# A change to a kernel

A Trainium2 kernel in Tile for eight cores. Each change is traced through the code before it is run; then its result is given, and at the end why.

## The inputs

From the reference program:

~~~python
kernel_name = 'mk_seq_postln_d1_jaxref_r4_01a5a1'
~~~

The reference program's inputs, by name, type and shape, before any split over the cores:

~~~text
L0_attn_x: bfloat16 [8, 512, 256]
L0_attn_Wkqv: bfloat16 [4, 256, 768]
L0_attn_Wm1: bfloat16 [4, 256, 512]
L0_attn_bm1: bfloat16 [4, 512]
L0_attn_Wm2: bfloat16 [4, 256, 256]
L0_attn_bm2: bfloat16 [4, 256]
L0_attn_gn_g: bfloat16 [4, 256]
L0_attn_gn_b: bfloat16 [4, 256]
L0_attn_Wf1: bfloat16 [4, 256, 512]
L0_attn_bf1: bfloat16 [4, 512]
L0_attn_Wf2: bfloat16 [4, 512, 256]
L0_attn_bf2: bfloat16 [4, 256]
L0_attn_ln_g: bfloat16 [4, 256]
L0_attn_ln_b: bfloat16 [4, 256]
L0_ffn_Wr: bfloat16 [256, 8]
L0_ffn_br: bfloat16 [8]
L0_ffn_W1: bfloat16 [8, 256, 1024]
L0_ffn_b1: bfloat16 [8, 1024]
L0_ffn_W2: bfloat16 [8, 1024, 256]
L0_ffn_b2: bfloat16 [8, 256]
~~~

## The kernel

This version passes the check below.

~~~python
import numpy as np
import concourse.bass as bass
from concourse import mybir
BF = mybir.dt.bfloat16
F32 = mybir.dt.float32
HF = mybir.dt.float16
I32 = mybir.dt.int32
ALU = mybir.AluOpType
ACTF = mybir.ActivationFunctionType
AX = mybir.AxisListType
L, T, D = 4, 512, 256
E, F = 8, 1024
H = 256
QM, QA, QB, QK = 1597263007.0, -3.2380736180447443, 4.713306446460327, 6.127038652446029
QC = QK ** -0.5
def input_shard_spec():
    return {"L0_attn_x": (("core_a", "core_b", "hbm"), None, None)}
def kernel(tc, ins, outs):
    nc = tc.nc
    out = outs[0]
    PE, ACT, DVE, POOL, SP = nc.tensor, nc.scalar, nc.vector, nc.gpsimd, nc.sync
    x_in = ins["L0_attn_x"]
    W1, W2, Wr = ins["L0_ffn_W1"], ins["L0_ffn_W2"], ins["L0_ffn_Wr"]
    rn_np = np.ascontiguousarray((1.0 + np.sqrt(np.arange(T, dtype=np.float32))).astype(np.float32).reshape(4, 128).T)
    rn_dram = nc.inline_tensor(rn_np, name="rn_tab")
    kt_np = np.zeros((1, 3, 2, 8), dtype=np.float32)
    kt_np[0, 0] = 1.0 / np.arange(1, 9, dtype=np.float32)
    kt_np[0, 1] = -kt_np[0, 0]
    kt_np[0, 2] = 1.0
    kt_np[0, 2, :, 0] = 0.0
    k_dram = nc.inline_tensor(kt_np.reshape(1, 48), name="k_tab")
    with (
        tc.sbuf_pool(name="const", bufs=1) as const,
        tc.sbuf_pool(name="wts", bufs=1) as wts,
        tc.sbuf_pool(name="act", bufs=2) as act,
        tc.sbuf_pool(name="small", bufs=4) as small,
        tc.psum_pool(name="ps", bufs=1) as psp,
    ):
        def psA(shape, dtype=F32):
            return psp.tile(shape, dtype, tag="pa", name="pa", bufs=4)
        def psB(shape, dtype=F32):
            return psp.tile(shape, dtype, tag="pb", name="pb", bufs=4)
        def rsqrt(vk, n, neg=False):
            z, w, t, r = (small.tile([128, n], F32, name=f"rq{i}_{n}") for i in range(4))
            DVE.tensor_scalar(z[:].bitcast(I32), vk.bitcast(I32), -0.5, QM - 2.0 ** 31 if neg else QM, op0=ALU.mult, op1=ALU.add)
            if n == 1:
                DVE.scalar_tensor_tensor(w[:], in0=z[:], scalar=z[:, 0:1], in1=vk, op0=ALU.mult, op1=ALU.mult)
            else:
                DVE.tensor_mul(w[:], z[:], z[:])
                DVE.tensor_mul(w[:], w[:], vk)
            DVE.scalar_tensor_tensor(t[:], in0=w[:], scalar=QA, in1=w[:], op0=ALU.add, op1=ALU.mult)
            i = DVE.scalar_tensor_tensor(r[:], in0=t[:], scalar=QB, in1=z[:], op0=ALU.add, op1=ALU.mult)
            return r, i
        def order(later, earlier):
            tc.add_manual_dep(later.ins, earlier.ins.name, mybir.DependencyInfo(mybir.DependencyClass.NoSync, mybir.DependencyReason.DATA), reason="order")
        pe_order = tc.manual_schedule(engines={mybir.EngineType.PE})
        identf = const.tile([128, 128], F32, name="identf")
        POOL.memset(identf[:], 1.0)
        POOL.affine_select(out=identf[:], in_=identf[:], compare_op=ALU.is_equal, fill=0.0, base=0, pattern=[[-1, 128]], channel_multiplier=1)
        ident = const.tile([128, 128], BF, name="ident")
        DVE.tensor_copy(ident[:], identf[:])
        identh = const.tile([128, 128], HF, name="identh")
        DVE.tensor_copy(identh[:], identf[:])
        mask2 = const.tile([128, H], F32, name="mask2")
        POOL.memset(mask2[:], 1.0)
        for b in (0, 128):
            POOL.affine_select(out=mask2[:, b:b + 128], in_=mask2[:, b:b + 128], compare_op=ALU.is_ge, fill=0.0, base=0, pattern=[[1, 128]], channel_multiplier=-1)
        epsc = const.tile([128, 2], F32, name="epsc")
        DVE.memset(epsc[:, 0:1], 0.0)
        DVE.memset(epsc[:, 1:2], 1e-5)
        ones = const.tile([128, 1], HF, name="ones")
        DVE.memset(ones[:], 1.0)
        onesp = const.tile([128, 128], F32, name="onesp")
        DVE.memset(onesp[:], 1.0 / 128.0)
        junk = const.tile([128, 512], BF, name="junk")
        DVE.memset(junk[:], 0.0)
        def warm(n, behind=None, pool=psA):
            p = pool([128, 512])
            for _ in range(n):
                i = PE.matmul(p[:], lhsT=junk[:, 0:128], rhs=junk[:], start=True, stop=True, skip_group_check=True)
                if behind is not None:
                    order(i, behind)
        x0N = const.tile([128, 4, D], BF, name="x0N")
        wsb = {}
        def loadw(name, key, l, cols, kc, eng=SP):
            t = wts.tile([128, kc, cols], BF, name=f"{key}_{l}")
            eng.dma_start(out=t[:], in_=ins["L0_attn_" + name][l].rearrange("(c p) n -> p c n", p=128))
            wsb[key, l] = t
        SP.dma_start(out=x0N[:, 0:2, :], in_=x_in[0, 0:H].rearrange("(c p) d -> p c d", p=128))
        loadw("Wkqv", "kqv", 0, 768, 2)
        SP.dma_start(out=x0N[:, 2:4, :], in_=x_in[0, H:T].rearrange("(c p) d -> p c d", p=128))
        names = [("L0_attn_bm1", 16), ("L0_attn_bm2", 8), ("L0_attn_gn_g", 8), ("L0_attn_gn_b", 8),
                 ("L0_attn_bf1", 16), ("L0_attn_bf2", 8), ("L0_attn_ln_g", 8), ("L0_attn_ln_b", 8)]
        rowsA = const.tile([80, 128], BF, name="rowsA")
        off = {}
        o = 0
        for n, r in names:
            off[n] = o
            o += r
        o = 0
        loadw("Wm1", "m1", 0, 512, 2)
        loadw("Wm2", "m2", 0, 256, 2)
        loadw("Wf1", "f1", 0, 512, 2)
        loadw("Wf2", "f2", 0, 256, 4)
        for i, (n, r) in enumerate(names):
            (POOL if i % 2 else SP).dma_start(out=rowsA[o:o + r, :], in_=ins[n].rearrange("l (c p) -> (l c) p", p=128))
            o += r
        rn = const.tile([128, 4], F32, name="rn")
        POOL.dma_start(out=rn[:], in_=rn_dram[:])
        lgr = const.tile([128, L, D], BF, name="lgr")
        lbr = const.tile([128, L, D], BF, name="lbr")
        POOL.dma_start(out=lgr[:].rearrange("p l d -> p (l d)"), in_=ins["L0_attn_ln_g"].rearrange("(o l) d -> o (l d)", o=1).partition_broadcast(128))
        POOL.dma_start(out=lbr[:].rearrange("p l d -> p (l d)"), in_=ins["L0_attn_ln_b"].rearrange("(o l) d -> o (l d)", o=1).partition_broadcast(128))
        lg3, lb3 = lgr[:, 3, :], lbr[:, 3, :]
        rowsB = const.tile([64, 128], BF, name="rowsB")
        for l in range(1, L):
            loadw("Wkqv", "kqv", l, 768, 2)
            loadw("Wm1", "m1", l, 512, 2)
            loadw("Wm2", "m2", l, 256, 2)
            loadw("Wf1", "f1", l, 512, 2)
            loadw("Wf2", "f2", l, 256, 4)
        ktab = const.tile([128, 3, 2, 8], F32, name="ktab")
        br_bc = const.tile([128, E], BF, name="br_bc")
        wr_sb = const.tile([128, 2, E], BF, name="wr_sb")
        b2_sb = const.tile([E, D], BF, name="b2_sb")
        SP.dma_start(out=rowsB[:], in_=ins["L0_ffn_b1"].rearrange("e (c p) -> (e c) p", p=128))
        SP.dma_start(out=ktab[:].rearrange("p a t k -> p (a t k)"), in_=k_dram[:].partition_broadcast(128))
        SP.dma_start(out=br_bc[:], in_=ins["L0_ffn_br"].rearrange("(o e) -> o e", o=1).partition_broadcast(128))
        SP.dma_start(out=wr_sb[:], in_=Wr.rearrange("(c p) e -> p c e", p=128))
        SP.dma_start(out=b2_sb[:], in_=ins["L0_ffn_b2"][:, :])
        w1_sb, w2_sb = [], []
        for e in range(E):
            t = wts.tile([128, 2, F], BF, name=f"w1_{e}")
            SP.dma_start(out=t[:], in_=W1[e].rearrange("(c p) n -> p c n", p=128))
            w1_sb.append(t)
            t = wts.tile([128, F // 128, D], BF, name=f"w2_{e}")
            SP.dma_start(out=t[:], in_=W2[e].rearrange("(c p) n -> p c n", p=128))
            w2_sb.append(t)
        pe_order.__enter__()
        ACT.preload_act_table(ACTF.Silu)
        warm(4)
        x0T = [const.tile([128, 2, H], HF, name=f"x0T{h}") for h in range(2)]
        for h in range(2):
            p = psA([128, 2, H], BF)
            for c in range(2):
                for t in range(2):
                    PE.transpose(p[:, c, t * 128:(t + 1) * 128], x0N[:, 2 * h + t, c * 128:(c + 1) * 128], ident[:])
            DVE.tensor_copy(x0T[h][:], p[:])
        cols = const.tile([128, 80], F32, name="cols")
        gbf = const.tile([128, 8], F32, name="gbf")
        bf2b = const.tile([128, 8], BF, name="bf2b")
        bm2b = const.tile([128, 8], BF, name="bm2b")
        gnc = const.tile([128, 8], F32, name="gnc")
        def columns():
            pb = psA([128, 128], BF)
            PE.transpose(pb[:, 0:80], rowsA[:], ident[0:80, 0:80])
            DVE.tensor_copy(cols[:], pb[:, 0:80])
            DVE.tensor_add(gbf[:], grp("L0_attn_gn_b"), grp("L0_attn_bf2"))
            DVE.tensor_copy(bf2b[:], grp("L0_attn_bf2"))
            DVE.tensor_copy(bm2b[:], grp("L0_attn_bm2"))
            DVE.tensor_scalar_mul(gnc[:], grp("L0_attn_gn_g"), QC)
        def col(n, l, c, per=2):
            i = off[n] + l * per + c
            return cols[:, i:i + 1]
        def grp(n, cnt=8):
            return cols[:, off[n]:off[n] + cnt]
        x0c = [const.tile([128, 2, D], HF, name=f"x0c{h}") for h in range(2)]
        x0k = [const.tile([128, 2], F32, name=f"x0k{h}") for h in range(2)]
        lgn = const.tile([128, D], HF, name="lgn")
        POOL.tensor_scalar_mul(lgn[:], lg3, -1.0)
        for h in range(2):
            for t in range(2):
                POOL.tensor_add(x0c[h][:, t, :], x0N[:, 2 * h + t, :], lb3)
        def center_input(h, after):
            s6 = small.tile([128, 2, 6], F32, name="cs6")
            m2 = small.tile([128, 2, 2], F32, name="cm2")
            for t in range(2):
                order(DVE.bn_stats(s6[:, t, :], x0c[h][:, t, :]), after)
                DVE.bn_aggr(m2[:, t, :], s6[:, t, :])
                POOL.tensor_scalar_sub(x0c[h][:, t, :], x0c[h][:, t, :], m2[:, t, 0:1])
            DVE.tensor_scalar(x0k[h][:], m2[:, :, 1], 1e-5, QK, op0=ALU.add, op1=ALU.mult)
        x1N = [const.tile([128, 2, D], HF, name=f"x1N{h}") for h in range(2)]
        x1T = [const.tile([128, 2, H], HF, name=f"x1T{h}") for h in range(2)]
        class Layer:
            def __init__(self, l, xT):
                self.l, self.xT = l, xT
                self.W, self.m1, self.m2, self.f1, self.f2 = (wsb[k, l] for k in ("kqv", "m1", "m2", "f1", "f2"))
                self.kT, self.qT, self.v, self.sd, self.rd, self.rvN, self.rvT, self.u, self.hgb, self.y, self.g, self.nat, self.x = ({} for _ in range(13))
                self.ft, self.ps, self.pm, self.sb, self.pre = {}, {}, {}, {}, []
            def fold_turn(self, parts, pool):
                for i, key in parts:
                    p = pool([128, 2, D], BF)
                    for o in range(2):
                        for c in range(2):
                            PE.transpose(p[:, o, c * 128:(c + 1) * 128], self.W[:, c, i * D + o * 128:i * D + (o + 1) * 128], ident[:])
                    t = act.tile([128, 2, D], BF, name=f"fold{key}", bufs=1)
                    ACT.copy(t[:], p[:])
                    self.ft[key] = t
            def fold_qk(self):
                p = psB([128, 2, D])
                for d in range(2):
                    for o in range(2):
                        PE.matmul(p[:, d, :], lhsT=self.ft["q"][:, o, d * 128:(d + 1) * 128], rhs=self.ft["k"][:, o, :],
                                  start=(o == 0), stop=(o == 1), skip_group_check=True)
                self.A = act.tile([128, 2, D], HF, name="foldA", bufs=2)
                ACT.mul(self.A[:], p[:], 1.0 / 16.0)
            def fold_vm(self):
                ps = []
                for d in range(2):
                    p = psB([128, 2 * D])
                    for o in range(2):
                        PE.matmul(p[:], lhsT=self.ft["v"][:, o, d * 128:(d + 1) * 128], rhs=self.m1[:, o, :], start=(o == 0), stop=(o == 1))
                    ps.append(p)
                self.vm_psum = ps
            def fold_vm_copy(self, after):
                m1 = act.tile([128, 2, 2 * D], HF, name="foldM", bufs=1)
                for d in range(2):
                    order(DVE.tensor_copy(m1[:, d, :], self.vm_psum[d][:]), after)
                self.m1 = m1
            def query(self, h):
                p = [psA([128, H])[:] for _ in range(2)]
                for c in range(2):
                    for m in range(2):
                        PE.matmul(p[m], lhsT=self.A[:, c, m * 128:(m + 1) * 128], rhs=self.xT[h][:, c, :],
                                  start=(c == 0), stop=(c == 1), skip_group_check=True)
                self.qT[h] = act.tile([128, 2, H], HF, name=f"qT{h}", bufs=1)
                ACT.copy(self.qT[h][:, 0, :], p[0])
                if h:
                    self.queried = DVE.tensor_copy(self.qT[h][:, 1, :], p[1])
                else:
                    ACT.copy(self.qT[h][:, 1, :], p[1])
            def values(self, h):
                n = act.tile([128, 2, D], HF, name=f"v{h}", bufs=1)
                if h == 0:
                    for t in range(2):
                        POOL.tensor_mul(n[:, t, :], self.nat_in[h][:, t, :], lgr[:, self.l - 1, :])
                        self.v_done = POOL.tensor_add(n[:, t, :], n[:, t, :], lbr[:, self.l - 1, :])
                else:
                    order(DVE.tensor_mul(n[:], self.nat_in[h][:], lgr[:, self.l - 1:self.l, :].to_broadcast([128, 2, D])), self.after_x)
                    DVE.tensor_add(n[:], n[:], lbr[:, self.l - 1:self.l, :].to_broadcast([128, 2, D]))
                self.v[h] = n
            def kq(self, h):
                for dst, base, nm in ((self.kT, 0, "kT"), (self.qT, 256, "qT")):
                    p = psA([128, 2, H])
                    for m in range(2):
                        for c in range(2):
                            PE.matmul(p[:, m, :], lhsT=self.W[:, c, base + m * 128:base + (m + 1) * 128], rhs=self.xT[h][:, c, :],
                                      start=(c == 0), stop=(c == 1), skip_group_check=True)
                    dst[h] = act.tile([128, 2, H], HF, name=nm + str(h), bufs=1)
                    if base == 0:
                        ACT.copy(dst[h][:], p[:])
                    else:
                        DVE.tensor_scalar_mul(dst[h][:], p[:], 1.0 / 16.0)
            def residual(self, h):
                hg = act.tile([128, 2, H], HF, name=f"hgb{h}", bufs=1)
                for c in range(2):
                    i = POOL.tensor_scalar_add(hg[:, c, :], self.xT[h][:, c, :], gbf[:, self.l * 2 + c:self.l * 2 + c + 1])
                    if self.l:
                        order(i, self.v_done)
                self.hgb[h] = hg
            def score(self, out, hk, j, hq, a, b):
                for c in range(2):
                    PE.matmul(out, lhsT=self.kT[hk][:, c, j * 128:(j + 1) * 128], rhs=self.qT[hq][:, c, a:b],
                              start=(c == 0), stop=(c == 1), skip_group_check=True)
            def diag(self, h):
                p = psA([128, H])
                for j in range(2):
                    self.score(p[:, j * 128:(j + 1) * 128], h, j, h, j * 128, (j + 1) * 128)
                self.sd[h] = act.tile([128, H], HF, name=f"sd{h}", bufs=1)
                DVE.tensor_mul(self.sd[h][:], p[:], mask2[:])
            def below(self, h):
                if h == 0:
                    p = psB([128, 128])
                    self.score(p[:], 0, 0, 0, 128, H)
                    self.sb[0] = act.tile([128, 128], HF, name="sb0", bufs=1)
                    ACT.copy(self.sb[0][:], p[:])
                else:
                    p = psA([128, 384])
                    self.score(p[:, 0:H], 0, 0, 1, 0, H)
                    self.score(p[:, H:384], 1, 0, 1, 128, H)
                    t = act.tile([128, 384], HF, name="sb1", bufs=1)
                    ACT.copy(t[:], p[:])
                    p = psA([128, H])
                    self.score(p[:], 0, 1, 1, 0, H)
                    u = act.tile([128, H], HF, name="so", bufs=1)
                    DVE.tensor_copy(u[:], p[:])
                    self.sb[1] = t[:, H:384]
                    self.so = [t, u]
            def vproj(self, h):
                p = psA([128, 2, D])
                for t in range(2):
                    for c in range(2):
                        PE.matmul(p[:, t, :], lhsT=self.xT[h][:, c, t * 128:(t + 1) * 128], rhs=self.W[:, c, 512:768],
                                  start=(c == 0), stop=(c == 1), skip_group_check=True)
                self.v[h] = act.tile([128, 2, D], HF, name=f"v{h}", bufs=1)
                ACT.copy(self.v[h][:], p[:])
            def blocks(self, h, i):
                own = [(self.v[h][:, i, :], self.sd[h][:, i * 128:(i + 1) * 128])]
                if i == 1:
                    own.append((self.v[h][:, 0, :], self.sb[h]))
                if h == 1:
                    own += [(self.v[0][:, j, :], self.so[j][:, i * 128:(i + 1) * 128]) for j in range(2)]
                return own
            def denom(self, h):
                p = psB([128, 2])
                for i in range(2):
                    bl = self.blocks(h, i)
                    for k, (_, s) in enumerate(bl):
                        PE.matmul(p[:, i:i + 1], lhsT=s, rhs=ones[:], start=(k == 0), stop=(k == len(bl) - 1), skip_group_check=True)
                r = small.tile([128, 2], F32, name=f"rd{h}")
                DVE.tensor_reduce(out=r[:], in_=p[:].unsqueeze(2), axis=AX.X, op=ALU.add, apply_absolute_value=True)
                DVE.tensor_max(r[:], r[:], rn[:, 2 * h:2 * h + 2])
                DVE.reciprocal(r[:], r[:])
                self.rd[h] = r
            def mix(self, h, i):
                if i == 0:
                    self.rvN[h] = act.tile([128, 2, D], HF, name=f"rvN{h}", bufs=1)
                p = psA([128, D])
                bl = self.blocks(h, i)
                for k, (v, s) in enumerate(bl):
                    PE.matmul(p[:], lhsT=s, rhs=v, start=(k == 0), stop=(k == len(bl) - 1), skip_group_check=True)
                return p
            def mix_out(self, h, i, p):
                return (ACT.mul if i else DVE.tensor_scalar_mul)(self.rvN[h][:, i, :], p[:], self.rd[h][:, i:i + 1])
            def turn(self, h):
                p = psA([128, 2, H], HF)
                for c in range(2):
                    for t in range(2):
                        PE.transpose(p[:, c, t * 128:(t + 1) * 128], self.rvN[h][:, t, c * 128:(c + 1) * 128], identh[:])
                t = act.tile([128, 2, H], HF, name=f"rvT{h}", bufs=1)
                order(DVE.tensor_copy(t[:], p[:]), self.mixed)
                self.rvT[h] = t
            def gated(self, h):
                sg = act.tile([128, 2, H], HF, name=f"sg{h}", bufs=1)
                u = act.tile([128, 2, H], HF, name=f"uT{h}", bufs=1)
                for gate in (1, 0):
                    if h == 0:
                        p = [psB([128, H])[:] for _ in range(2)]
                    else:
                        bank = psB([128, 2, H])
                        p = [bank[:, f, :] for f in range(2)]
                    for f in range(2):
                        o0 = gate * 256 + f * 128
                        for c in range(2):
                            PE.matmul(p[f], lhsT=self.m1[:, c, o0:o0 + 128], rhs=self.rvT[h][:, c, :],
                                      start=(c == 0), stop=(c == 1), skip_group_check=True)
                    if gate:
                        for f in range(2):
                            self.silu = ACT.activation(sg[:, f, :], p[f], ACTF.Silu, bias=col("L0_attn_bm1", self.l, 2 + f, 4))
                    else:
                        self.gated_in = p, sg, u
            def gate_mul(self, h):
                p, sg, u = self.gated_in
                for f in range(2):
                    if h == 0 and f == 1:
                        a = act.tile([128, H], HF, name="am1", bufs=1)
                        self.silu = ACT.activation(a[:], p[f], ACTF.Identity, bias=col("L0_attn_bm1", self.l, f, 4))
                        DVE.tensor_mul(u[:, f, :], a[:], sg[:, f, :])
                    else:
                        DVE.scalar_tensor_tensor(u[:, f, :], in0=p[f], scalar=col("L0_attn_bm1", self.l, f, 4), in1=sg[:, f, :], op0=ALU.add, op1=ALU.mult)
                self.u[h] = u
            def pre_norm(self):
                self.pst = psA([128, 2])
                PE.matmul(self.pst[:], lhsT=onesp[:], rhs=epsc[:], start=True, stop=False)
                self.gall = small.tile([128, 4], F32, name="gall")
                POOL.tensor_copy(self.gall[:, 0:2], gnc[:, self.l * 2:self.l * 2 + 2])
            def proj_bias(self, h):
                if h == 1:
                    bank = psA([128, 2, H])
                    pm = [bank[:, m, :] for m in range(2)]
                else:
                    pm = [psA([128, H])[:] for m in range(2)]
                for m in range(2):
                    b = self.l * 2 + m
                    PE.matmul(pm[m], lhsT=ident[:], rhs=bm2b[:, b:b + 1].to_broadcast([128, H]), start=(m == 0 or h == 0), stop=False, skip_group_check=True)
                self.pm[h] = pm
                if h == 1:
                    self.bank = bank
            def proj(self, h):
                pm = self.pm[h]
                if h == 1:
                    self.st = small.tile([128, 3, 6], F32, name="st")
                for c in range(2):
                    for m in range(2):
                        PE.matmul(pm[m], lhsT=self.m2[:, c, m * 128:(m + 1) * 128], rhs=self.u[h][:, c, :],
                                  start=False, stop=(c == 1), skip_group_check=True)
                if h == 1:
                    DVE.bn_stats(self.st[:, 0, :], self.bank[:].rearrange("p m t -> p (m t)"))
                else:
                    for m in range(2):
                        DVE.bn_stats(self.st[:, 1 + m, :], pm[m])
                self.pm[h] = pm
            def ffn_bias(self, after=None):
                self.bfc = const.tile([128, 4], F32, name=f"bfc{self.l}")
                pb = psA([128, 4])
                for f in range(4):
                    for c in range(2):
                        PE.matmul(pb[:, f:f + 1], lhsT=self.f1[:, c, f * 128:(f + 1) * 128], rhs=bf2b[:, self.l * 2 + c:self.l * 2 + c + 1], start=(c == 0), stop=(c == 1), skip_group_check=True)
                o0 = off["L0_attn_bf1"] + self.l * 4
                i = DVE.tensor_sub(self.bfc[:], cols[:, o0:o0 + 4], pb[:])
                if after is not None:
                    order(i, after)
            def ffn_pre(self, i):
                p = psB([128, 2, H])
                for c in range(2):
                    for f in range(2):
                        o0 = (2 * i + f) * 128
                        PE.matmul(p[:, f, :], lhsT=self.f1[:, c, o0:o0 + 128], rhs=self.hgb[0][:, c, :],
                                  start=(c == 0 and f == 0), stop=False, skip_group_check=True)
                self.pre.append(p)
            def stats(self):
                mv = small.tile([128, 2], F32, name="mv")
                DVE.bn_aggr(mv[:], self.st[:].rearrange("p a b -> p (a b)"))
                DVE.scalar_tensor_tensor(mv[:, 1:2], in0=mv[:, 0:1], scalar=mv[:, 0:1], in1=mv[:, 1:2], op0=ALU.mult, op1=ALU.add)
                PE.matmul(self.pst[:], lhsT=onesp[:], rhs=mv[:], start=False, stop=True)
            def norm(self):
                mu, ex = self.pst[:, 0:1], self.pst[:, 1:2]
                nv, z, w, t = (small.tile([128, 1], F32, name=f"gn{i}") for i in range(4))
                zz, gr = (small.tile([128, 4], F32, name=f"gz{i}") for i in range(2))
                ga = self.gall
                DVE.tensor_scalar(nv[:], mu, mu, ex, op0=ALU.mult, op1=ALU.subtract)
                i = DVE.tensor_scalar(z[:].bitcast(I32), nv[:].bitcast(I32), -0.5, QM - 2.0 ** 30, op0=ALU.mult, op1=ALU.add)
                order(DVE.tensor_scalar(ga[:, 2:4], ga[:, 0:2], mu, -1.0, op0=ALU.mult, op1=ALU.mult), i)
                i = DVE.scalar_tensor_tensor(w[:], in0=z[:], scalar=z[:, 0:1], in1=nv[:], op0=ALU.mult, op1=ALU.mult)
                order(DVE.tensor_mul(zz[:], ga[:], z[:].to_broadcast([128, 4])), i)
                DVE.scalar_tensor_tensor(t[:], in0=w[:], scalar=-QA, in1=w[:], op0=ALU.add, op1=ALU.mult)
                DVE.scalar_tensor_tensor(gr[:], in0=t[:].to_broadcast([128, 4]), scalar=QB, in1=zz[:], op0=ALU.add, op1=ALU.mult)
                yn = {h: act.tile([128, 2, H], HF, name=f"yn{h}", bufs=1) for h in range(2)}
                self.y = {h: act.tile([128, 2, H], HF, name=f"yT{h}", bufs=1) for h in range(2)}
                DVE.tensor_scalar(yn[0][:, 0, :], self.pm[0][0], gr[:, 0:1], gr[:, 2:3], op0=ALU.mult, op1=ALU.add)
                for h, m in ((0, 1), (1, 0), (1, 1)):
                    ACT.activation(yn[h][:, m, :], self.pm[h][m], ACTF.Identity, bias=gr[:, 2 + m:3 + m], scale=gr[:, m:m + 1])
                for m in range(2):
                    self.normed = DVE.tensor_add(self.y[1][:, m, :], yn[1][:, m, :], self.hgb[1][:, m, :])
                DVE.tensor_add(self.y[0][:], yn[0][:], self.hgb[0][:])
                self.yn = yn
            def ffn_in(self, h):
                g = act.tile([128, 4, H], BF, name=f"gT{h}", tag="g2k", bufs=4)
                ps = self.pre if h == 0 else [psA([128, 2, H]) for _ in range(2)]
                y = self.yn[0] if h == 0 else self.y[1]
                steps = [(c, f) for c in range(2) for f in range(4)] if h == 0 else [(c, f) for f in range(4) for c in range(2)]
                for c, f in steps:
                    PE.matmul(ps[f // 2][:, f % 2, :], lhsT=self.f1[:, c, f * 128:(f + 1) * 128], rhs=y[:, c, :],
                              start=(h == 1 and c == 0 and f % 2 == 0), stop=(c == 1), skip_group_check=True)
                for f in range(4):
                    self.gelu = ACT.activation(g[:, f, :], ps[f // 2][:, f % 2, :], ACTF.Gelu, bias=self.bfc[:, f:f + 1])
                self.g[h] = g
            def ffn_out(self, h):
                ps = []
                for t in range(2):
                    p = psB([128, D])
                    ts = slice(t * 128, (t + 1) * 128)
                    for c in range(2):
                        PE.matmul(p[:, c * 128:(c + 1) * 128], lhsT=self.y[h][:, c, ts], rhs=identh[:], start=(c == 0), stop=False, skip_group_check=True)
                    for k in range(4):
                        PE.matmul(p[:], lhsT=self.g[h][:, k, ts], rhs=self.f2[:, k, :], start=False, stop=(k == 3), skip_group_check=True)
                    ps.append(p[:])
                self.ps[h] = ps
            def layer_norm_all(self):
                s6 = small.tile([128, 4, 6], F32, name="s6a")
                m2 = small.tile([128, 4, 2], F32, name="m2a")
                vk = small.tile([128, 4], F32, name="vka")
                qc = {h: act.tile([128, 2, D], HF, name=f"qc{h}", bufs=1) for h in range(2)}
                rs = []
                for i in range(4):
                    ps = self.ps[i // 2][i % 2]
                    DVE.bn_stats(s6[:, i, :], ps)
                    aggr = DVE.bn_aggr(m2[:, i, :], s6[:, i, :])
                    ACT.activation(qc[i // 2][:, i % 2, :], ps, ACTF.Identity, bias=m2[:, i, 0:1], scale=-1.0)
                for a, b in ((3, 4), (0, 3)):
                    i = DVE.tensor_scalar(vk[:, a:b], m2[:, a:b, 1], 1e-5, QK, op0=ALU.add, op1=ALU.mult)
                    if b == 3:
                        order(i, aggr)
                    r, i = rsqrt(vk[:, a:b], b - a, neg=True)
                    rs = [r[:, j:j + 1] for j in range(b - a)] + rs
                    if a == 3:
                        r_end = i
                self.r_end = r_end
                last = r_end
                for h in (1, 0):
                    nat = act.tile([128, 2, D], HF, name=f"xh{h}", bufs=1)
                    for t in range(2):
                        i = DVE.tensor_scalar_mul(nat[:, t, :], qc[h][:, t, :], rs[2 * h + t])
                        if (h, t) != (1, 1):
                            order(i, last)
                        if h:
                            last = i
                    self.nat[h] = nat
            def layer_norm(self, h, after=None):
                s6, q6 = (small.tile([128, 2, 6], F32, name=f"ls{i}") for i in range(2))
                m2, mq = (small.tile([128, 2, 2], F32, name=f"lm{i}") for i in range(2))
                cov, vk, vq, v2, mean = (small.tile([128, 2], F32, name=f"lv{i}") for i in range(5))
                qc, qg, su = (act.tile([128, 2, D], HF, name=f"{n}{h}", bufs=1) for n in ("qc", "xh", "yT"))
                pr = act.tile([128, 2, D], F32, name="cprod", tag="g2k", bufs=4)
                for t in range(2):
                    i = DVE.bn_stats(s6[:, t, :], self.ps[h][t])
                    if after is not None:
                        order(i, after)
                    DVE.bn_aggr(m2[:, t, :], s6[:, t, :])
                    ACT.activation(qc[:, t, :], self.ps[h][t], ACTF.Identity, bias=m2[:, t, 0:1], scale=-1.0)
                DVE.tensor_scalar(vk[:], m2[:, :, 1], 1e-5, QK, op0=ALU.add, op1=ALU.mult)
                rs, _ = rsqrt(vk[:], 2)
                for t in range(2):
                    i = DVE.tensor_mul(qg[:, t, :], qc[:, t, :], lgn[:])
                for t in range(2):
                    POOL.tensor_mul(pr[:, t, :], qg[:, t, :], x0c[h][:, t, :])
                    ACT.activation(pr[:, t, :], pr[:, t, :], ACTF.Identity, scale=2.0 * QK / D, accum_out=cov[:, t:t + 1])
                    order(DVE.bn_stats(q6[:, t, :], qg[:, t, :]), i)
                    DVE.bn_aggr(mq[:, t, :], q6[:, t, :])
                DVE.tensor_scalar_mul(vq[:], mq[:, :, 1], QK)
                for t in range(2):
                    DVE.scalar_tensor_tensor(v2[:, t:t + 1], in0=vq[:, t:t + 1], scalar=rs[:, t:t + 1], in1=cov[:, t:t + 1], op0=ALU.mult, op1=ALU.add)
                    DVE.scalar_tensor_tensor(v2[:, t:t + 1], in0=v2[:, t:t + 1], scalar=rs[:, t:t + 1], in1=x0k[h][:, t:t + 1], op0=ALU.mult, op1=ALU.add)
                r2, _ = rsqrt(v2[:], 2)
                DVE.tensor_mul(mean[:], mq[:, :, 0], rs[:])
                for t in range(2):
                    DVE.scalar_tensor_tensor(su[:, t, :], in0=qg[:, t, :], scalar=rs[:, t:t + 1], in1=x0c[h][:, t, :], op0=ALU.mult, op1=ALU.add)
                for t in range(2):
                    self.first = DVE.tensor_scalar(x1N[h][:, t, :], su[:, t, :], mean[:, t:t + 1], r2[:, t:t + 1], op0=ALU.subtract, op1=ALU.mult)
                self.nat[h] = x1N[h]
            def out(self, h):
                x = act.tile([128, 2, H], HF, name=f"xT{h}") if self.l < L - 1 else x1T[h]
                for c in range(2):
                    pt = psA([128, H], HF)
                    for t in range(2):
                        PE.transpose(pt[:, t * 128:(t + 1) * 128], self.nat[h][:, t, c * 128:(c + 1) * 128], identh[:])
                    if self.l == L - 1:
                        (ACT.copy if c else DVE.tensor_copy)(x[:, c, :], pt[:])
                    elif c:
                        ACT.activation(x[:, c, :], pt[:], ACTF.Identity, bias=col("L0_attn_ln_b", self.l, c), scale=col("L0_attn_ln_g", self.l, c))
                    else:
                        self.turned_x = DVE.tensor_scalar(x[:, c, :], pt[:], col("L0_attn_ln_g", self.l, c), col("L0_attn_ln_b", self.l, c), op0=ALU.mult, op1=ALU.add)
                self.x[h] = x
        prev = None
        for l in range(L):
            if l == 0:
                layers = [Layer(i, dict(enumerate(x0T))) for i in range(L)]
                y = layers[0]
                warm(4)
                y.kq(0)
                y.kq(1)
                y.vproj(0)
                y.diag(1)
                y.below(1)
                y.vproj(1)
            else:
                y = layers[l]
                prev.out(1)
                prev.out(0)
                y.xT, y.nat_in, y.after_x = prev.x, prev.nat, prev.turned_x
                for h in range(2):
                    y.kT[h] = y.xT[h]
                y.query(1)
                y.values(0)
                y.query(0)
                y.values(1)
                y.diag(1)
                y.below(1)
            y.diag(0)
            y.below(0)
            y.denom(1)
            p = {(1, 0): y.mix(1, 0)}
            y.denom(0)
            for k in ((1, 1), (0, 0), (0, 1)):
                p[k] = y.mix(*k)
            for k in p:
                i = y.mix_out(*k, p[k])
                if k == (0, 0):
                    y.mixed = i
            if l == 0:
                columns()
                y.ffn_bias()
            for h in range(2):
                y.residual(h)
            nxt = layers[l + 1] if l < L - 1 else None
            if l == 0:
                nxt.fold_turn([(1, "q")], psA)
            y.turn(1)
            y.turn(0)
            if l == 0:
                nxt.fold_turn([(0, "k")], psB)
            y.proj_bias(1)
            y.gated(1)
            y.gate_mul(1)
            y.gated(0)
            y.gate_mul(0)
            y.proj(1)
            y.proj_bias(0)
            y.pre_norm()
            y.proj(0)
            order(ACT.preload_act_table(ACTF.Gelu), y.silu)
            if l == 0:
                nxt.fold_qk()
            if nxt:
                nxt.fold_turn([(2, "v")], psB)
            if l + 2 < L:
                layers[l + 2].fold_turn([(1, "q"), (0, "k")], psB)
            y.ffn_pre(0)
            y.stats()
            y.ffn_pre(1)
            if nxt:
                nxt.fold_vm()
            else:
                warm(4, pool=psB)
            y.norm()
            if nxt:
                nxt.fold_vm_copy(y.normed)
            else:
                center_input(0, y.normed)
            y.ffn_in(0)
            y.ffn_in(1)
            if l < L - 1:
                order(ACT.preload_act_table(ACTF.Silu), y.gelu)
                y.ffn_out(0)
                y.ffn_out(1)
                y.layer_norm_all()
                nxt.ffn_bias(y.r_end)
                if l + 2 < L:
                    layers[l + 2].fold_qk()
                    warm(6)
                else:
                    warm(8)
            else:
                y.ffn_out(0)
                y.layer_norm(0)
                y.ffn_out(1)
                warm(14)
                y.out(0)
                warm(2)
            prev = y
        pb = psA([128, 128], BF)
        PE.transpose(pb[:, 0:64], rowsB[:], ident[0:64, 0:64])
        b1c = const.tile([128, 64], F32, name="b1c")
        DVE.tensor_copy(b1c[:], pb[:, 0:64])
        wrh = const.tile([128, 2, E], BF, name="wrh")
        POOL.tensor_scalar_mul(wrh[:], wr_sb[:], 0.5)
        brh = const.tile([128, 2, E], F32, name="brh")
        POOL.tensor_scalar_mul(brh[:], br_bc[:].unsqueeze(1).to_broadcast([128, 2, E]), 0.5)
        gate = [const.tile([128, 2, E], F32, name=f"gate{h}") for h in range(2)]
        acc = [const.tile([128, 2, D], F32, name=f"acc{h}") for h in range(2)]
        def router(h):
            S = [128, 2, E]
            p = psA(S)
            for t in range(2):
                for c in range(2):
                    PE.matmul(p[:, t, :], lhsT=x1T[h][:, c, t * 128:(t + 1) * 128], rhs=wrh[:, c, :], start=(c == 0), stop=(c == 1), skip_group_check=True)
            X = small.tile([128, 2, 2, E], F32, name="rX", bufs=2)
            DVE.tensor_add(X[:, 0], p[:], brh[:])
            for t in range(2):
                DVE.max(X[:, 1, t, :], X[:, 0, t, :])
            mx = small.tile([128, 2], F32, name="rmx", bufs=2)
            DVE.tensor_copy(mx[:], X[:, 1, :, 0])
            C = small.tile([128, 2, 2, E], F32, name="rC", bufs=2)
            for k in range(2):
                DVE.tensor_tensor(X[:, k], X[:, k], mx[:].unsqueeze(2).to_broadcast(S), op=ALU.subtract)
            DVE.tensor_copy(C[:, 0], X[:, 1])
            DVE.tensor_mul(C[:, 1], X[:, 1], X[:, 1])
            PS = small.tile([128, 2, 2, E], F32, name="rP", bufs=2)
            for k in range(2):
                DVE.tensor_tensor_scan(PS[:, k].rearrange("p t k -> p (t k)"), ktab[:, 2].rearrange("p t k -> p (t k)"),
                                       C[:, k].rearrange("p t k -> p (t k)"), 0.0, op0=ALU.mult, op1=ALU.add)
            mean = small.tile(S, F32, name="rmean", bufs=2)
            DVE.tensor_mul(mean[:], PS[:, 0], ktab[:, 0])
            a = small.tile(S, F32, name="ra", bufs=2)
            DVE.scalar_tensor_tensor(a[:], in0=PS[:, 1], scalar=1.0, in1=ktab[:, 1], op0=ALU.subtract, op1=ALU.mult)
            dl = small.tile(S, F32, name="rdl", bufs=2)
            DVE.tensor_mul(dl[:], mean[:], mean[:])
            DVE.tensor_add(dl[:], dl[:], a[:])
            DVE.tensor_scalar(dl[:], dl[:], 1e-30, QK, op0=ALU.max, op1=ALU.mult)
            dlf = dl[:].rearrange("p t k -> p (t k)")
            z, _ = rsqrt(dlf, 2 * E)
            DVE.scalar_tensor_tensor(dlf, in0=dlf, scalar=1.0 / QK, in1=z[:], op0=ALU.mult, op1=ALU.mult)
            tau = small.tile(S, F32, name="rtau", bufs=2)
            DVE.tensor_sub(tau[:], mean[:], dl[:])
            ok = small.tile(S, F32, name="rok", bufs=2)
            DVE.tensor_tensor(ok[:], tau[:], X[:, 1], op=ALU.is_le)
            DVE.scalar_tensor_tensor(tau[:], in0=tau[:], scalar=1.0, in1=ok[:], op0=ALU.add, op1=ALU.mult)
            taus = small.tile([128, 2], F32, name="rtaus", bufs=2)
            DVE.reduce_max(taus[:], tau[:], axis=AX.X)
            pr = small.tile(S, F32, name="rpr", bufs=2)
            DVE.scalar_tensor_tensor(pr[:], in0=X[:, 0], scalar=1.0, in1=taus[:].unsqueeze(2).to_broadcast(S), op0=ALU.add, op1=ALU.subtract)
            DVE.scalar_tensor_tensor(pr[:], in0=pr[:], scalar=0.0, in1=pr[:], op0=ALU.max, op1=ALU.mult)
            sm = small.tile([128, 2], F32, name="rsm", bufs=2)
            DVE.reduce_sum(sm[:], pr[:], axis=AX.X)
            DVE.reciprocal(sm[:], sm[:])
            DVE.tensor_tensor(pr[:], pr[:], sm[:].unsqueeze(2).to_broadcast(S), op=ALU.mult)
            DVE.scalar_tensor_tensor(gate[h][:], in0=pr[:], scalar=1e-9, in1=pr[:], op0=ALU.is_gt, op1=ALU.mult)
            gb = small.tile(S, BF, name="rgb", bufs=2)
            DVE.tensor_copy(gb[:], gate[h][:])
            return gb
        def acc_turn(h, gb):
            pt = psA([E, H], BF)
            for t in range(2):
                PE.transpose(pt[:, t * 128:(t + 1) * 128], gb[:, t, :], ident[:])
            gt = small.tile([E, H], BF, name="rgt", bufs=2)
            DVE.tensor_copy(gt[:], pt[:])
            return gt
        def acc_start(h, gt):
            p = psA([128, 2, D])
            for t in range(2):
                PE.matmul(p[:, t, :], lhsT=gt[:, t * 128:(t + 1) * 128], rhs=b2_sb[:], start=True, stop=True, skip_group_check=True)
            DVE.tensor_add(acc[h][:], p[:], x1N[h][:])
        def hidden(e, h, t0, n):
            hT = act.tile([128, F // 128, n], BF, name=f"hT{n}", tag="h4k" if n == 256 else "g2k", bufs=2 if n == 256 else 4)
            per = 512 // n
            for fg in range(F // 128 // per):
                p = psA([128, per, n])
                for i in range(per):
                    f = fg * per + i
                    for c in range(2):
                        PE.matmul(p[:, i, :], lhsT=w1_sb[e][:, c, f * 128:(f + 1) * 128], rhs=x1T[h][:, c, t0:t0 + n],
                                  start=(c == 0), stop=(c == 1), skip_group_check=True)
                for i in range(per):
                    f = fg * per + i
                    b = b1c[:, e * 8 + f:e * 8 + f + 1]
                    if f % 4 == 3:
                        relu = DVE.tensor_scalar(hT[:, f, :], p[:, i, :], b, 0.0, op0=ALU.add, op1=ALU.max)
                    else:
                        ACT.activation(hT[:, f, :], p[:, i, :], ACTF.Relu, bias=b)
            return hT, relu
        def mix_mm(e, h, t0, n, hT):
            k = n // 128
            p = psB([128, k, D])
            for t in range(k):
                for f in range(F // 128):
                    PE.matmul(p[:, t, :], lhsT=hT[:, f, t * 128:(t + 1) * 128], rhs=w2_sb[e][:, f, :],
                              start=(f == 0), stop=(f == 7), skip_group_check=True)
            return p
        def mix_add(e, h, t0, n, p):
            for t in range(n // 128):
                tt = t0 // 128 + t
                DVE.scalar_tensor_tensor(acc[h][:, tt, :], in0=p[:, t, :], scalar=gate[h][:, tt, e:e + 1], in1=acc[h][:, tt, :], op0=ALU.mult, op1=ALU.add)
        groups = [(0, 0, 256), (1, 0, 128), (1, 128, 128)]
        seq = [(g, e) for g in range(3) for e in range(E)]
        every0 = const.tile([128, 8, 2 * D], BF, name="every0")
        def finish(g):
            h, t0, n = groups[g]
            k = n // 128
            t1 = t0 // 128
            mine = small.tile([128, k, D], BF, name=f"mine{g}", bufs=1)
            s6 = small.tile([128, k, 6], F32, name=f"fs{k}")
            m2 = small.tile([128, k, 2], F32, name=f"fm{k}")
            for t in range(k):
                DVE.bn_stats(s6[:, t, :], acc[h][:, t1 + t, :])
                DVE.bn_aggr(m2[:, t, :], s6[:, t, :])
            vk = small.tile([128, k], F32, name=f"fv{k}")
            DVE.tensor_scalar(vk[:], m2[:, :, 1], 1e-5, QK, op0=ALU.add, op1=ALU.mult)
            z, _ = rsqrt(vk[:], k)
            for t in range(k):
                DVE.tensor_scalar(mine[:, t, :], acc[h][:, t1 + t, :], m2[:, t, 0:1], z[:, t:t + 1], op0=ALU.subtract, op1=ALU.mult)
            ev = every0 if g == 0 else act.tile([128, 8, D], BF, name=f"every{g}", tag="h4k", bufs=2)
            with tc.collective(replica_groups=[list(range(8))], shared_outs=[ev[:]], sems=1) as cc:
                (recv,) = cc.sems
                cc.remote_dma_broadcast_einops(ev[:], mine[:].rearrange("p c d -> p (c d)"), remote_sem=recv, repeat="R p f -> S p R f")
                cc.wait_inc(recv, 16, acquire=[ev[:]])
            a = h * H + t0
            for t in range(k):
                (SP if t == 0 else ACT).dma_start(out=out[:, a + t * 128:a + (t + 1) * 128].rearrange("r p d -> p r d"), in_=ev[:, :, t * D:(t + 1) * D])
        gb0 = router(0)
        hid = {seq[0]: hidden(0, *groups[0])}
        center_input(1, hid[seq[0]][1])
        prev.layer_norm(1, hid[seq[0]][1])
        held = []
        for i, (g, e) in enumerate(seq):
            if i + 1 < len(seq):
                g2, e2 = seq[i + 1]
                hid[g2, e2] = hidden(e2, *groups[g2])
            if i == 2:
                acc_start(0, gt0)
            if i == 3:
                prev.out(1)
            if i == 4:
                gb1 = router(1)
            if i == 7:
                acc_start(1, gt1)
            ys = mix_mm(e, *groups[g], hid.pop((g, e))[0])
            if i == 1:
                gt0 = acc_turn(0, gb0)
            if i == 6:
                gt1 = acc_turn(1, gb1)
            held.append((e, *groups[g], ys))
            if i >= 2:
                for a in held:
                    mix_add(*a)
                held = []
            if e == E - 1:
                finish(g)
        pe_order.__exit__(None, None, None)
~~~

## The check

Each version is built for the chip and then run in the instruction-level simulator with its race detector on. The run must end, and the outputs must be finite and agree with the reference within bounds. A version can fail by a data race, a semaphore race, a deadlock, NaN or inf, wrong values, a read of memory that it has not written, or a refusal by the build. The simulator fills memory that was never written with NaN and refuses most reads of bytes that still belong to an earlier tile. Tile gives a tile its slot at its first write; tiles of one tag take their slots in the order in which the code first writes them, while other ready work may be reordered; a deadlock over slots is found when the kernel is built.

## Change 1, to the kernel above

~~~diff
--- before.py
+++ after.py
@@ -87,8 +87,12 @@
             eng.dma_start(out=t[:], in_=ins["L0_attn_" + name][l].rearrange("(c p) n -> p c n", p=128))
             wsb[key, l] = t
         SP.dma_start(out=x0N[:, 0:2, :], in_=x_in[0, 0:H].rearrange("(c p) d -> p c d", p=128))
-        loadw("Wkqv", "kqv", 0, 768, 2)
-        SP.dma_start(out=x0N[:, 2:4, :], in_=x_in[0, H:T].rearrange("(c p) d -> p c d", p=128))
+        kqv0 = wts.tile([128, 2, 768], BF, name="kqv_0")
+        wsb["kqv", 0] = kqv0
+        for a, b in ((0, 512), (512, 768)):
+            SP.dma_start(out=kqv0[:, :, a:b], in_=ins["L0_attn_Wkqv"][0, :, a:b].rearrange("(c p) n -> p c n", p=128))
+            if a == 0:
+                SP.dma_start(out=x0N[:, 2:4, :], in_=x_in[0, H:T].rearrange("(c p) d -> p c d", p=128))
         names = [("L0_attn_bm1", 16), ("L0_attn_bm2", 8), ("L0_attn_gn_g", 8), ("L0_attn_gn_b", 8),
                  ("L0_attn_bf1", 16), ("L0_attn_bf2", 8), ("L0_attn_ln_g", 8), ("L0_attn_ln_b", 8)]
         rowsA = const.tile([80, 128], BF, name="rowsA")
@@ -140,7 +144,7 @@
         ACT.preload_act_table(ACTF.Silu)
         warm(4)
         x0T = [const.tile([128, 2, H], HF, name=f"x0T{h}") for h in range(2)]
-        for h in range(2):
+        def turn_input(h):
             p = psA([128, 2, H], BF)
             for c in range(2):
                 for t in range(2):
@@ -187,15 +191,19 @@
                 self.W, self.m1, self.m2, self.f1, self.f2 = (wsb[k, l] for k in ("kqv", "m1", "m2", "f1", "f2"))
                 self.kT, self.qT, self.v, self.sd, self.rd, self.rvN, self.rvT, self.u, self.hgb, self.y, self.g, self.nat, self.x = ({} for _ in range(13))
                 self.ft, self.ps, self.pm, self.sb, self.pre = {}, {}, {}, {}, []
-            def fold_turn(self, parts, pool):
+            def fold_copy(self, key):
+                t = act.tile([128, 2, D], BF, name=f"fold{key}", bufs=1)
+                ACT.copy(t[:], self.ft[key][:])
+                self.ft[key] = t
+            def fold_turn(self, parts, pool, hold=False):
                 for i, key in parts:
                     p = pool([128, 2, D], BF)
                     for o in range(2):
                         for c in range(2):
                             PE.transpose(p[:, o, c * 128:(c + 1) * 128], self.W[:, c, i * D + o * 128:i * D + (o + 1) * 128], ident[:])
-                    t = act.tile([128, 2, D], BF, name=f"fold{key}", bufs=1)
-                    ACT.copy(t[:], p[:])
-                    self.ft[key] = t
+                    self.ft[key] = p
+                    if not hold:
+                        self.fold_copy(key)
             def fold_qk(self):
                 p = psB([128, 2, D])
                 for d in range(2):
@@ -536,13 +544,17 @@
             if l == 0:
                 layers = [Layer(i, dict(enumerate(x0T))) for i in range(L)]
                 y = layers[0]
-                warm(4)
+                turn_input(0)
+                warm(2)
                 y.kq(0)
+                turn_input(1)
                 y.kq(1)
                 y.vproj(0)
                 y.diag(1)
                 y.below(1)
                 y.vproj(1)
+                columns()
+                layers[1].fold_turn([(1, "q")], psB, hold=True)
             else:
                 y = layers[l]
                 prev.out(1)
@@ -559,6 +571,8 @@
             y.diag(0)
             y.below(0)
             y.denom(1)
+            if l == 0:
+                layers[1].fold_turn([(0, "k")], psB, hold=True)
             p = {(1, 0): y.mix(1, 0)}
             y.denom(0)
             for k in ((1, 1), (0, 0), (0, 1)):
@@ -568,17 +582,13 @@
                 if k == (0, 0):
                     y.mixed = i
             if l == 0:
-                columns()
-                y.ffn_bias()
+                layers[1].fold_copy("q")
+                layers[1].fold_copy("k")
             for h in range(2):
                 y.residual(h)
             nxt = layers[l + 1] if l < L - 1 else None
-            if l == 0:
-                nxt.fold_turn([(1, "q")], psA)
             y.turn(1)
             y.turn(0)
-            if l == 0:
-                nxt.fold_turn([(0, "k")], psB)
             y.proj_bias(1)
             y.gated(1)
             y.gate_mul(1)
@@ -591,6 +601,7 @@
             order(ACT.preload_act_table(ACTF.Gelu), y.silu)
             if l == 0:
                 nxt.fold_qk()
+                y.ffn_bias()
             if nxt:
                 nxt.fold_turn([(2, "v")], psB)
             if l + 2 < L:
~~~

### Trace

1. The hunks in order.
 - Weights: the one load of `kqv_0` becomes two column loads, `[0:512]` and `[512:768]`, into one `wts` tile, with the second half of `x0N` between them.
 - Input turn: the loop over `h` becomes `turn_input(h)` (tag `pa`, writes `x0T[h]`).
 - Fold: `fold_copy` is split from `fold_turn`, and `hold=True` leaves the PSUM tile in `self.ft[key]`.
 - Layer 0 start: `turn_input(0)`, `warm(2)`, `kq(0)`, `turn_input(1)`, and so on. `columns()` and a held q fold in `pb` come after `vproj(1)`.
 - After `denom(1)`: a held k fold in `pb`.
 - After the mixes: `columns()` and `y.ffn_bias()` are replaced by two `fold_copy` calls, and the old folds around `turn` are gone.
 - After `nxt.fold_qk()`: `y.ffn_bias()` appears (tag `pa`).

2. Weights. The tile is `[128, 2, 768]`. `kqv0[:, :, a:b]` receives `ins["L0_attn_Wkqv"][0, :, a:b]` viewed as `[128, 2, b - a]`, with widths 512 and 256. Together they cover 0..767. `kq` reads columns 0..511 (`base` 0 and 256), `vproj` reads 512..767, and the folds read `i * D` up to 767. `wsb["kqv", 0]` is set before `Layer` looks it up. Each read depends on a tracked write of that tile, and Tile makes the semaphores. Nothing remains unwritten.

3. Input turn. Does `kq(h)` read `x0T[h]` before its copy? `turn_input(0)` precedes `kq(0)` and `turn_input(1)` precedes `kq(1)`. `vproj(0)`, `diag(1)` and `vproj(1)` follow both. `Layer(i, dict(enumerate(x0T)))` only takes the tile handles, and both handles exist. Closed by `DVE.tensor_copy(x0T[h][:], p[:])` in each call.

4. `columns()` moved earlier. It reads `rowsA` (loaded by DMA long before), `ident`, and `off`, which is filled before. `grp` is defined before the call. It writes `cols`, `gbf`, `bf2b`, `bm2b` and `gnc`. The first readers are `residual` (`gbf`), `proj_bias` (`bm2b`), `gated` (`cols`), `pre_norm` (`gnc`) and `ffn_bias` (`bf2b`), and all of them stand later in the code. Closed.

5. Held folds in `pb` (4 slots). First writes in order: q fold, `below(0)`, `denom(1)`, k fold, `denom(0)`. The fifth needs a slot. `below(0)` is freed by `ACT.copy(self.sb[0][:], p[:])`, which needs only PE work already issued. The q fold is freed by its ACT copy, which also needs only PE work already issued. `denom(1)` is freed by a DVE reduce whose input precedes it. Could the ACT copy of q be stuck behind `mix_out(1, 1)` or `mix_out(0, 1)` on ACT, which wait on later PE work? Only PE is under `manual_schedule`, and the `below(0)` and `denom(1)` slots come free on their own anyway, so `denom(0)` gets one. Then `gated(1)` takes two `pb` tiles, by which time the fold copies depend on nothing further from PE. No cycle here.

6. `fold_qk` reads `self.ft["q"]` and `self.ft["k"]`. After the two `fold_copy` calls these names hold the SBUF tiles `foldq` and `foldk`, so PE reads SBUF as it must. In the other `fold_turn` calls `hold` is False, so the copy follows at once. The operands are legal: `ACT.copy` takes a bf16 PSUM read into a bf16 SBUF write.

7. `pa` in the first half of layer 0: one bank per tile, 4 slots. `turn_input(0)`, the warm tile, two from `kq(0)`, `turn_input(1)`, two from `kq(1)`, `vproj(0)`, `diag(1)`, two from `below(1)`, `vproj(1)`, `columns`, `diag(0)`, then four mixes. Every consumer of these is an ACT or DVE copy that needs no later PE instruction, except the mixes. `mix_out` needs `rd[1]` and `rd[0]`. `denom(0)` is issued before the second mix, so these close too.

8. `pa` around the new `ffn_bias`. The first writes after the turns, in PE order, are:
 - `proj_bias(1)`: `bank = psA([128, 2, H])`, 2 × 256 × 4 = 2048 bytes, slot one.
 - `proj_bias(0)`: `pm = [psA([128, H])[:] for m in range(2)]`, slots two and three.
 - `pre_norm()`: `self.pst = psA([128, 2])`, slot four.
 Each of these PSUM tiles is padded to one bank, and tag `pa` has `bufs=4`, so all four are taken.

9. When do these four come free?
 - `bank` is `pm[1]`, last read by the `ACT.activation(yn[h][:, m, :], self.pm[h][m], ...)` calls in `norm()`.
 - `pm[0]` is last read in `norm()` by `DVE.tensor_scalar(yn[0][:, 0, :], self.pm[0][0], ...)` and one of those ACT calls.
 - `pst` is last read in `norm()` as `mu` and `ex`.
 Every one of these readers needs `pst` to be finished, since it reads `pst` itself or needs `gr`, which is derived from it. That finish is `PE.matmul(self.pst[:], lhsT=onesp[:], rhs=mv[:], start=False, stop=True)` in `stats()`.

10. Where does `ffn_bias` stand against `stats()`? The changed order at `l == 0` is `proj(0)`, Gelu preload, `nxt.fold_qk()`, `y.ffn_bias()`, folds in `pb`, `ffn_pre(0)`, `y.stats()`. `ffn_bias` does `pb = psA([128, 4])`; despite the local name its tag is `pa`. Its first `PE.matmul` is a fifth `pa` tile.

11. Can PE pass over it? `pe_order = tc.manual_schedule(engines={mybir.EngineType.PE})` is entered before the first warm matmul and left at the end, so PE keeps the written order. The Trainium skill's TensorE page says only LDWEIGHTS is pulled ahead and MATMULs stay in program order. So the `stats()` matmul cannot run before the `ffn_bias` matmul.

12. The cycle: the `ffn_bias` matmul waits for a `pa` slot; each slot waits for a read in `norm()`; those reads wait for `gr` or for `pst` itself, hence for the `stats()` matmul; that matmul stands behind `ffn_bias` on PE. Could one slot be freed earlier by some other route? `bn_stats` in `proj` reads the `pm` tiles early, but `norm()` reads them again, so they stay owned. No printed line frees any of the four before `norm()`.

13. Do the remaining users in this window show another `pa` request? `fold_qk` uses `psB`, `fold_turn([(2, "v")], psB)` uses `pb`, `ffn_pre` and `fold_vm` use `psB`, and the last layer calls `warm(4, pool=psB)`. For layers 1 to 3, `nxt.ffn_bias(y.r_end)` comes after `layer_norm_all`, when all four slots are free. Before the change layer 0 called it ahead of `proj_bias(1)`. The new call is the only `pa` request inside the window.

14. Weighing: the loads, the turn, the column move and the held folds close. The moved `ffn_bias` asks for a fifth bank of tag `pa` while four are pinned by work that must follow it on PE. This does not depend on timing, since the PE order and the slot count are fixed. The forecast is a slot deadlock, found when the kernel is built and ahead of any value being compared.

Verdict before the run: it deadlocks (chance of passing: 3 in 100).

### Result

The version deadlocked.

~~~text
concourse.bass_interp.DeadlockException: Deadlock detected!
Tile pa_496 (needed by I-497, InstMatmult from kernel.py::406) is waiting for a slot of tag 'pa' (without tag= or offset=, a tile's tag is its name) of pool 'ps' (bufs=4); all of that tag's slots are held by pa_428, pa_473, pa_474, pa_477.
If the tiles on a line above must be live at the same time, raise bufs= for their tag or give some of them another tag.
Core 0, ins I-498, InstMatmult from kernel.py::406 deadlocked waiting for instruction I-497, InstMatmult from kernel.py::406 to start in instruction I-498
Core 0, ins I-499, InstMatmult from kernel.py::406 deadlocked waiting for instruction I-498, InstMatmult from kernel.py::406 to start in instruction I-499
Core 0, ins I-503, InstMatmult from kernel.py::406 deadlocked waiting for instruction I-498, InstMatmult from kernels/tile_own_3
~~~

## Trying a fix

Steps 8 to 12 found this fault. The message's `pa_496`, needed by I-497, is the fifth `pa` tile, likely that of `y.ffn_bias()`; `pa_428`, `pa_473`, `pa_474` and `pa_477` hold all four slots. The repair supplies a `pb` bank there, keeping the new position.

~~~diff
--- before.py
+++ after.py
@@ -399,7 +399,7 @@
                         DVE.bn_stats(self.st[:, 1 + m, :], pm[m])
                 self.pm[h] = pm
-            def ffn_bias(self, after=None):
+            def ffn_bias(self, after=None, pool=psA):
                 self.bfc = const.tile([128, 4], F32, name=f"bfc{self.l}")
-                pb = psA([128, 4])
+                pb = pool([128, 4])
                 for f in range(4):
                     for c in range(2):
@@ -602,5 +602,5 @@
             if l == 0:
                 nxt.fold_qk()
-                y.ffn_bias()
+                y.ffn_bias(pool=psB)
             if nxt:
                 nxt.fold_turn([(2, "v")], psB)
~~~

Layer 0 then asks for no fifth `pa` bank between `pre_norm()` and `norm()`. The added `pb` tile is released by `DVE.tensor_sub`, which needs only its own matmuls and `cols`. The three fold tiles after it are released by ACT copies, so both `ffn_pre` tiles and both `fold_vm` tiles fit the four `pb` slots. Later layers keep `pa`. A fault behind the deadlock, in the held folds or split loads, remains possible but none is visible. Chance of passing: 91 in 100.

The patched version passed the check.

The passing run confirms that the `pb` bank removes the deadlock and that no second fault shows in the check; the patched version was not run on a chip. The patch cures the fault and adds no order edge. It keeps the late call and the rest of the change, and gives up one turn of a `pb` bank. The call could also have stood on `pa` just before `y.proj_bias(1)`.

## Why change 1 failed

The rule that decides the case: when PE keeps its written order, a matmul that needs a new slot can never start if every slot of its tag is held until work that needs a matmul written after it. It comes from the code, `bufs=4` and `tc.manual_schedule(engines={mybir.EngineType.PE})`, and the message shows the waiting matmul and the four tiles that hold the slots.

Before the change, `y.ffn_bias()` stood ahead of `proj_bias(1)`. There it asked for its bank before the four pinned tiles did, and its only reader, the `DVE.tensor_sub` into `bfc`, could free the bank for them without anything from `stats()`.

On a chip. The build stops while the instructions are being ordered, so no program exists and nothing reaches a chip.

The trace in hindsight. The forecast was right, and steps 8 to 12 decided it.

Step 7 is false in a detail: "Every consumer of these is an ACT or DVE copy". The second `kq` tile is read by `DVE.tensor_scalar_mul`, `diag` by `DVE.tensor_mul`, and the `warm` tile by nothing. Its conclusion stands. Step 2 is also false in a detail: it lists the folds among the readers of `kqv_0`, but `fold_turn` is called only on layers 1 to 3 and reads their own `kqv` tiles, whose loads the change leaves alone. The coverage of columns 0..767 by `kq` and `vproj` is as it says.

The patched version passed with the split loads, the moved `columns()`, the held folds and the late `ffn_bias` kept, so those doubts close for the check.

To carry over. When a call that opens a PSUM tile moves within a manually ordered PE stream, count the tiles of its tag live at the new place, and ask whether any of them is freed without matmuls written later.
